# A change to a kernel

A Trainium2 kernel in raw Bass. Each change is traced through the code before it is run; then its result is given, and at the end why.

## The inputs

The reference program's inputs, by name, type and shape:

~~~text
x: float32 [64, 64, 128]
ctx_1024: float32 [64, 64, 128]
mask_BxS2_ik1: int32 [64, 64]
L0_attn_W_qkv: float32 [384, 128]
L0_attn_W_proj: float32 [128, 128]
L0_xattn_Wq: float32 [128, 128]
L0_xattn_bq: float32 [128]
L0_xattn_Wk: float32 [128, 128]
L0_xattn_bk: float32 [128]
L0_xattn_Wv: float32 [128, 128]
L0_xattn_bv: float32 [128]
L0_xattn_Wo: float32 [128, 128]
L0_xattn_bo: float32 [128]
L0_xattn_temperature: float32 [16, 1, 1]
L0_ffn_router_w: float32 [8, 128]
L0_ffn_router_b: float32 [8]
L0_ffn_gate_w: float32 [8, 512, 128]
L0_ffn_up_w: float32 [8, 512, 128]
L0_ffn_down_w: float32 [8, 128, 512]
L1_attn_Wq: float32 [128, 1024]
L1_attn_Wk: float32 [128, 1024]
L1_attn_Wv: float32 [128, 1024]
L1_attn_Wo: float32 [1024, 128]
L1_attn_bo: float32 [128]
L1_ffn_clip_x: float32 [1]
L1_ffn_clip_down: float32 [1]
L1_ffn_w_gate: float32 [352, 128]
L1_ffn_w_up: float32 [352, 128]
L1_ffn_w_down: float32 [128, 352]
~~~

## The kernel

This version passes the check below. Parts that the changes do not touch are left out, as marked.

~~~python
from contextlib import ExitStack
import numpy as np
import concourse.bass as bass
from concourse import mybir
P = 128
B, T, C = 64, 64, 128
NU = B * T // P
H = 16
D0 = C // H
EPS = 1e-5
NEG = -1e30
F32 = mybir.dt.float32
BF16 = mybir.dt.bfloat16
I32 = mybir.dt.int32
# ... lines 15 to 21 left out
    step(0, 0, prev=False, nxt=True)
# ... lines 23 to 29 left out
    step(0, 0, prev=False, nxt=2)
# ... lines 31 to 33 left out
    for blk in range(n_blocks - 3, n_blocks):
        step(blk, blk % 2, prev=True, nxt=min(2, n_blocks - 1 - blk))
    epilogue()
def run_blocks_farther(eng, n_blocks, prologue, step, epilogue):
    prologue()
    step(0, 0, prev=False, nxt=3)
    with eng.Fori(0, n_blocks // 2 - 2) as i:
        step(i * 2 + 1, 1, prev=True, nxt=3)
        step(i * 2 + 2, 0, prev=True, nxt=3)
    for blk in range(n_blocks - 3, n_blocks):
        step(blk, blk % 2, prev=True, nxt=n_blocks - 1 - blk)
    epilogue()
def wait_here(eng, sem, value, passed):
    eng.wait_ge(sem, value)
    eng.sem_inc(passed, 1)
# ... lines 49 to 56 left out
def run_phase(nc, phase, *args, **named):
    with nc.cleanup_on_exit():
        phase(nc, *args, **named)
# ... lines 60 to 65 left out
        block = ctx.enter_context(nc.Block())
        @block.sync
        def _(sp):
            for _, staged, name in narrowed:
                sp.dma_start(staged[:], k.d[name]).then_inc(staged_in, 16)
            sp.dma_start(k.ident[:], k.d["c_ident"]).then_inc(k.loaded, 16)
            sp.dma_start(k.ones_row[:], k.d["c_ones_row"]).then_inc(k.loaded, 16)
            sp.dma_start(k.X[:], k.d["x"].rearrange("(u r) t d -> (r t) u d", r=2)).then_inc(k.loaded, 16)
        @block.vector
        def _(dve):
            dve.wait_ge(staged_in, 16 * len(narrowed))
            for dst, staged, _ in narrowed:
                nc.vector.tensor_copy(dst[:], staged[:])
def narrow_attention_phase(nc, k, cross):
    UB = 4
    NB = NU // UB
    BB = 2 * UB
    TOK = UB * P
# ... lines 84 to 89 left out
    with ExitStack() as ctx:
        def sb(name, shape, dt=F32):
            return ctx.enter_context(nc.sbuf_tensor(f"{n}_{name}", shape, dt))
        def ps(name, shape):
            return ctx.enter_context(nc.psum_tensor(f"{n}_{name}_ps", shape, F32))
        def sem(name):
            return nc.alloc_semaphore(f"{n}_{name}")
        wq = sb("wq", [P, C])
        wk = sb("wk", [P, C])
        wv = sb("wv", [P, 2, C // 2])
        wo = sb("wo", [P, C])
# ... lines 101 to 104 left out
        bias_row = sb("bias_row", [P, C])
# ... lines 106 to 131 left out
        weights = sem("weights")
# ... lines 133 to 166 left out
        passed = sem("passed")
        N_WEIGHTS = 10 if cross else 5
        block = ctx.enter_context(nc.Block())
        def later(number, least):
            return not isinstance(number, int) or number >= least
# ... lines 172 to 174 left out
        def _(sp):
# ... lines 176 to 185 left out
            def prologue():
                load_ctx(0, 0)
                load_ctx(1, 1)
            def step(blk, p, prev, nxt):
                if nxt == 2 and cross:
                    wait_here(sp, v_ps, blk + 1, passed)
                    load_ctx(blk + 2, p)
            run_blocks_far(sp, NB, prologue, step, lambda: None)
        @block.gpsimd
        def _(pool):
# ... lines 196 to 213 left out
            def prologue():
# ... lines 215 to 228 left out
            def step(blk, p, prev, nxt):
                if nxt:
                    spread_k(blk + 1, 1 - p)
                if nxt == 2:
                    power(blk + 2)
                add_bias(blk)
            run_blocks_far(pool, NB, prologue, step, lambda: None)
        @block.tensor
        def _(pe):
# ... lines 238 to 260 left out
            def scores(blk, u, p):
# ... lines 262 to 268 left out
                rows = [slice(64 * r, 64 * r + 64) for r in range(2)]
# ... lines 270 to 311 left out
            def prologue():
                pe.wait_ge(k.loaded, 3 * 16)
                pe.wait_ge(weights, 16 * N_WEIGHTS)
# ... lines 315 to 362 left out
        def _(act):
            def evacuate_xT(nb):
# ... lines 365 to 367 left out
                nc.scalar.activation(xnT[:], G_ps[:], ACT.Copy).then_inc(xnT_ready, 1)
            def evacuate_k(nb):
# ... lines 370 to 374 left out
                else:
                    nc.scalar.activation(KT[:], G_ps[:], ACT.Copy).then_inc(kT_ready, 1)
            def evacuate_q(nb, p):
# ... lines 378 to 383 left out
                else:
                    nc.scalar.activation(QT[:, p, :], G_ps[:], ACT.Copy).then_inc(qT_ready, 1)
# ... lines 386 to 394 left out
            def evacuate_oT(blk):
# ... lines 396 to 398 left out
                nc.scalar.activation(OT[:], G_ps[:], ACT.Copy).then_inc(oT_ready, 1)
            def exponentials(blk, u):
                act.wait_ge(d_ready, blk * UB + u + 1)
                nc.scalar.activation(E[:, u % 2, :], E[:, u % 2, :], ACT.Exp,
                                     scale=1.0 if cross else float(D0) ** -0.5).then_inc(e_ready, 1)
            def evacuate_e(blk, u):
# ... lines 405 to 408 left out
                nc.scalar.activation(ET[:, u % 2, :], ET_ps[:], ACT.Copy).then_inc(et_ready, 1)
            def prologue():
                act.wait_ge(weights, 16 * N_WEIGHTS)
                if cross:
                    act.wait_ge(bias_ps, 1)
                    nc.scalar.activation(bias_row[:], PV_ps[:, 0:C], ACT.Copy).then_inc(bias_ready, 1)
# ... lines 415 to 444 left out
        def _(dve):
            def statistics(nb):
# ... lines 447 to 449 left out
                wait_here(dve, stats_done, nb * 2 + 1, passed)
# ... lines 451 to 454 left out
                nc.vector.tensor_scalar(var_eps[:], mv[:, :, 1], EPS, None, ALU.add).then_inc(var_ready, 1)
# ... lines 456 to 474 left out
            def normalise_o(blk, u, p):
# ... lines 476 to 482 left out
                nc.vector.tensor_tensor(O[:, p, u, :].rearrange("p (j r e) -> p j r e", j=PAIRS, r=2),
                                        pv[:, :, 0:2 * D0].rearrange("p j (r e) -> p j r e", r=2),
                                        rsum[:].rearrange("p (j r) -> p j r", r=2).unsqueeze(3)
                                        .broadcast_to([P, PAIRS, 2, D0]), ALU.mult).then_inc(o_ready, 1)
            def add_residual(blk):
# ... lines 488 to 491 left out
                nc.vector.tensor_tensor(x, G_ps[:].rearrange("p (u c) -> p u c", u=UB), x, ALU.add).then_inc(x_done, 1)
            def prologue():
# ... lines 494 to 496 left out
                dve.wait_ge(weights, 16 * N_WEIGHTS)
                if cross:
                    nc.vector.reciprocal(temp[:], temp[:]).then_inc(q_tables, 1)
                    dve.wait_ge(q_tables, 1)
                    nc.vector.tensor_scalar(qscale[:], temp[:], float(D0) ** -0.5, None, ALU.mult).then_inc(q_tables, 1)
                    dve.wait_ge(q_tables, 2)
                    nc.vector.tensor_scalar(qbias[:], bq[:], qscale[:, 0:1], None, ALU.mult).then_inc(q_tables, 1)
# ... lines 504 to 507 left out
            def step(blk, p, prev, nxt):
                for u in range(UB):
                    if u == 2 and prev:
                        add_residual(blk - 1)
                    if u == 2 and nxt == 2:
                        normalise(blk + 2)
                    if u + LAG < UB or nxt:
                        subtract_max(*ahead(blk, u, p, LAG)[:2])
                    if u == 0 and nxt == 2:
                        statistics(blk + 2)
                    normalise_o(blk, u, p)
            run_blocks_far(dve, NB, prologue, step, lambda: add_residual(NB - 1))
def mixture_phases(nc, k):
    NE = 8
    F = 512
    FC = F // P
    NT = 2 * NU + NE
    d = k.d
    with ExitStack() as ctx:
        def sb(name, shape, dt=F32):
            return ctx.enter_context(nc.sbuf_tensor(f"m0_{name}", shape, dt))
# ... lines 529 to 541 stand in the diff
    NE = 8
    d = k.d
    with ExitStack() as ctx:
        def sb(name, shape, dt=F32):
            return ctx.enter_context(nc.sbuf_tensor(f"r_{name}", shape, dt))
        def sem(name):
            return nc.alloc_semaphore(f"r_{name}")
# ... lines 549 to 570 left out
        passed = sem("passed")
        block = ctx.enter_context(nc.Block())
        def later(blk, least):
            return not isinstance(blk, int) or blk >= least
# ... lines 575 to 581 left out
        def _(sp):
            sp.dma_start(rw[:], d["L0_ffn_router_w"]).then_inc(loaded, 16)
            sp.dma_start(rb[:], d["L0_ffn_router_b"]).then_inc(loaded, 16)
            for w, name in ((gate_w, "gate_w"), (up_w, "up_w"), (down_w, "down_w")):
                sp.dma_start(w[:], d[f"L0_ffn_{name}"]).then_inc(w_loaded, 16)
            def body(blk, p):
                wait_here(sp, xn_ready, blk + 1, passed)
                rows = k.xn_rows[bass.ds(blk * (UB * P), UB * P), :].rearrange("(u t) c -> t u c", t=P)
                sp.dma_start(rows, xn[:, p]).then_inc(kept[p], 16)
            pairs(sp, body)
            for q in kept:
                sp.wait_ge(q, NB // 2 * 16)
        @block.gpsimd
        def _(pool):
            nc.gpsimd.memset(minus_half[:], -0.5).then_inc(setup, 1)
            pool.wait_ge(setup, 1)
            pool.wait_ge(var_ready, 1)
            for blk in range(NB):
                b = slice(blk * UB, (blk + 1) * UB)
                nc.gpsimd.tensor_tensor(rstd[:, b], var_eps[:, b], minus_half[:, b], ALU.pow).then_inc(rstd_ready, 1)
# ... lines 602 to 630 left out
        def _(act):
            def evacuate_xT(blk, p):
# ... lines 633 to 635 left out
                nc.scalar.activation(xnT[:, p, :], T_ps[p][:], ACT.Copy).then_inc(xnT_ready, 1)
            def keep_logits(blk, p):
                act.wait_ge(l_ps, blk + 1)
                nc.scalar.activation(LG[:, bass.ds(blk * UB, UB), :], L_ps[p][:, 0:UB * NE].rearrange("p (u e) -> p u e", e=NE),
                                     ACT.Copy).then_inc(l_ready, 1)
# ... lines 641 to 650 left out
        def _(dve):
            all_statistics(nc, dve, k, stats, mv, var_eps, stats_done, var_ready)
            def body(blk, p):
                dve.wait_ge(rstd_ready, blk + 1)
                if later(blk, 2):
                    dve.wait_ge(xnT_ps, blk - 1)
                    dve.wait_ge(kept[p], blk // 2 * 16)
                for u in range(UB):
                    last = nc.vector.tensor_scalar(xn[:, p, u, :], k.X[:, blk * UB + u, :], mv[:, bass.ds(blk * UB + u, 1), 0:1].rearrange("p o c -> p (o c)"),
                                                   rstd[:, bass.ds(blk * UB + u, 1)],
# ... lines 661 to 667 stand in the diff
    NT = experts.shape[1]
    d = k.d
    with ExitStack() as ctx:
        def sb(name, shape, dt=F32):
            return ctx.enter_context(nc.sbuf_tensor(f"p_{name}", shape, dt))
        def sem(name):
            return nc.alloc_semaphore(f"p_{name}")
        upper = sb("upper", [P, P])
        ones = sb("ones", [P, P])
# ... lines 677 to 683 stand in the diff
        hot = sb("hot", [P, 2, NU, NE])
        rest = sb("rest", [P, NU, NE])
        chosen = sb("chosen", [P, N])
# ... lines 687 to 689 left out
        run = sb("run", [P, 2, N])
        place = sb("place", [P, N])
        count = sb("count", [P, NE])
        tiles_i = sb("tiles_i", [P, NE], I32)
# ... lines 694 to 699 left out
        tile_f = sb("tile_f", [P, 2, NU])
        row_f = sb("row_f", [P, 2, NU])
        row_hot = sb("row_hot", [P, 4, P])
        tile_hot = sb("tile_hot", [P, 4, NT])
        token_ps = ctx.enter_context(nc.psum_tensor("p_token_ps", [P, 512], F32))
# ... lines 705 to 711 left out
        counted = sem("counted")
        hot_ready = sem("hot_ready")
        placed = sem("placed")
        block = ctx.enter_context(nc.Block())
        @block.sync
        def _(sp):
            for dst, name in ((upper, "c_upper"), (ones, "c_ones"), (rank, "c_rank"), (tile_no, "c_tile_no"),
                              (row_no, "c_row_no"), (token_no, "c_token_no")):
                sp.dma_start(dst[:], d[name]).then_inc(loaded, 16)
# ... lines 721 to 738 left out
        def _(act):
            act.wait_ge(delta_ready, 1)
            nc.scalar.activation(ratio[:], delta[:], ACT.Exp).then_inc(ratio_ready, 1)
        @block.vector
        def _(dve):
            steps = [0]
            def chained(ins):
                steps[0] += 1
                ins.then_inc(chain, 1)
                dve.wait_ge(chain, steps[0])
            tt, ts = nc.vector.tensor_tensor, nc.vector.tensor_scalar
# ... lines 750 to 760 left out
            tt(delta[:], best[:, 1], best[:, 0], ALU.subtract).then_inc(delta_ready, 1)
            tt(chosen[:].rearrange("p (u e) -> p u e", e=NE), hot[:, 0], hot[:, 1], ALU.add).then_inc(chosen_ready, 1)
# ... lines 763 to 794 left out
            chained(ts(base[:, 1 - b], base[:, b], float(P), None, ALU.mult))
            chained(tt(place[:].rearrange("p (u e) -> p u e", e=NE), place[:].rearrange("p (u e) -> p u e", e=NE),
                       base[:, 1 - b].unsqueeze(1).broadcast_to([P, NU, NE]), ALU.add))
            for i in range(2):
                chained(tt(picked[:], hot[:, i], place[:].rearrange("p (u e) -> p u e", e=NE), ALU.mult))
                chained(nc.vector.tensor_reduce(slot_f[:, i], picked[:], AX.X, ALU.add))
            chained(nc.vector.tensor_copy(slots[:], slot_f[:]))
            chained(ts(tile_i[:], slots[:], 7, None, ALU.arith_shift_right))
            chained(nc.vector.tensor_copy(tile_f[:], tile_i[:]))
            chained(ts(row_f[:], tile_f[:], -float(P), None, ALU.mult))
            chained(tt(row_f[:], row_f[:], slot_f[:], ALU.add))
            def hot_ones(i, u, q, wait_for):
# ... lines 807 to 813 stand in the diff
            with dve.Fori(1, NU // 4) as i:
                for q in range(4):
                    hot_ones(0, i * 4 + q, q, i * 4 + q - 3)
            with dve.Fori(0, NU // 4) as i:
# ... lines 818 to 828 stand in the diff
        def ps(name):
            return ctx.enter_context(nc.psum_tensor(f"e_{name}_ps", [P, 512], F32))
        def sem(name):
            return nc.alloc_semaphore(f"e_{name}")
        where = sb("where", [P, Q, 1], I32)
        x = sb("x", [P, Q, C])
        xT = sb("xT", [P, 2, P])
        silu = sb("silu", [P, 2, F])
# ... lines 837 to 843 stand in the diff
        Y_ps = [ps(f"Y{i}") for i in range(2)]
        where_ready = sem("where_ready")
        x_in = [sem(f"x_in{i}") for i in range(Q)]
# ... lines 847 to 849 left out
        up_done = sem("up_done")
        silu_ready = sem("silu_ready")
        hT_ready = sem("hT_ready")
# ... lines 853 to 859 stand in the diff
            return not isinstance(t, int) or t >= least
        def tiles(eng, body):
            for j in range(Q):
                body(j, j, NT)
            with eng.Fori(1, NT // Q - 1) as i:
                for j in range(Q):
# ... lines 866 to 880 stand in the diff
                e = nc.scalar.value_load(experts[0:1, bass.ds(t, 1)], min_val=0, max_val=7)
                if later(t, 2):
                    act.wait_ge(up_done, t - 1)
                nc.scalar.activation(gate_here[:, p, :], gate_w[:, bass.ds(e * F, F)], ACT.Copy)
                nc.scalar.activation(up_here[:, p, :], up_w[:, bass.ds(e * F, F)], ACT.Copy).then_inc(w_here, 1)
            act.wait_ge(w_loaded, 48)
            fetch(0, 0)
            fetch(1, 1)
            def body(t, j, left):
                p = j % 2
                if later(t, 2):
                    act.wait_ge(hT_ready, t - 1)
                act.wait_ge(gate_done, t + 1)
                nc.scalar.activation(silu[:, p, :], G_ps[p][:], ACT.Silu).then_inc(silu_ready, 1)
                if left > 2:
                    fetch(t + 2, p)
            tiles(act, body)
        @block.tensor
        def _(pe):
            def turn_x(t, j):
                pe.wait_ge(x_in[j], (t // Q + 1) * 16)
# ... lines 902 to 917 left out
            def down(t, j, e):
                p = j % 2
                pe.wait_ge(hT_ready, t + 1)
                if later(t, 2):
                    pe.wait_ge(y_ready, t - 1)
# ... lines 923 to 926 left out
            pe.wait_ge(w_loaded, 48)
# ... lines 928 to 930 left out
            def body(t, j, left):
                if left > 2:
                    turn_x(t + 2, (j + 2) % Q)
                if left > 1:
                    gate_up(t + 1, (j + 1) % Q)
                if later(t, 1):
                    down(t - 1, (j - 1) % Q, expert_of(t - 1))
            tiles(pe, body)
            down(NT - 1, Q - 1, expert_of(NT - 1))
        @block.vector
        def _(dve):
            def x_turned(t, p):
                dve.wait_ge(xT_done, t + 1)
# ... lines 944 to 954 stand in the diff
            x_turned(1, 1)
            def body(t, j, left):
                p = j % 2
                if left > Q:
                    nc.vector.tensor_copy(where[:, j, :], tokens[:, bass.ds(t + Q, 1)]).then_inc(where_ready, 1)
                if left > 2:
                    x_turned(t + 2, p)
                dve.wait_ge(silu_ready, t + 1)
                dve.wait_ge(up_done, t + 1)
                if later(t, 2):
# ... lines 965 to 981 stand in the diff
    BB = 2 * UB
    TOK = UB * P
    D1 = 64
    G = H // 4
    GH = 4
    ITEMS = NB * G
    SCALE = float(D1) ** -0.5
    n = "a1"
    d = k.d
    with ExitStack() as ctx:
        def sb(name, shape, dt=F32):
            return ctx.enter_context(nc.sbuf_tensor(f"{n}_{name}", shape, dt))
        def ps(name, shape):
# ... lines 995 to 1001 stand in the diff
        wv = sb("wv", [P, G, GH * D1])
        wo = sb("wo", [P, G, 2, C])
        bias_row = sb("bias_row", [P, C])
        cos = sb("cos", [P, T])
        sin = sb("sin", [P, T])
# ... lines 1007 to 1027 left out
        V_ps = VQ_ps[:, 0, :]
        Q_ps = VQ_ps[:, 1, :]
        KE_ps = ps("KE", [P, 512])
        Y_ps = ps("Y", [P, 512])
# ... lines 1032 to 1039 stand in the diff
        rstd_ready = sem("rstd_ready")
        centre_ready = sem("centre_ready")
        xn_ready = sem("xn_ready")
        x_biased = sem("x_biased")
# ... lines 1044 to 1067 left out
        passed = sem("passed")
        N_WEIGHTS = 7
        block = ctx.enter_context(nc.Block())
        def item_at(blk, g):
            return blk + g // G, g % G
        def later(number, least):
            return not isinstance(number, int) or number >= least
        def at_most_all(number):
# ... lines 1076 to 1084 stand in the diff
                if later(nb, 1):
                    pool.wait_ge(xn_ready, nb)
                pool.wait_ge(var_ready, nb + 1)
                nc.gpsimd.tensor_tensor(rstd[:], var_eps[:], minus_half[:], ALU.pow).then_inc(rstd_ready, 1)
            def rotate(dst, src):
                nc.gpsimd.tensor_tensor(dst[:, 0, :], src[:, 0, 0, :], src[:, 1, 1, :], ALU.subtract)
                return nc.gpsimd.tensor_tensor(dst[:, 1, :], src[:, 1, 0, :], src[:, 0, 1, :], ALU.add)
# ... lines 1092 to 1103 left out
            def normalise_e(blk, g):
# ... lines 1105 to 1107 left out
                nc.gpsimd.tensor_tensor(e, e, rsum[:, g % 2, :].unsqueeze(2).broadcast_to([P, GH * UB, T]), ALU.mult)\
                    .then_inc(en_ready, 1)
            def add_bias(blk):
                pool.wait_ge(xn_ready, blk + 1)
# ... lines 1112 to 1131 stand in the diff
                rotate_q(0, 0)
                rotate_k(0, 0)
                rotate_q(0, 1)
                rotate_k(0, 1)
                power(1)
# ... lines 1137 to 1144 stand in the diff
                        power(blk + 2)
                    if g + 3 < G or nxt:
                        rotate_q(*item_at(blk, g + 3))
                    if g + 1 < G or nxt:
# ... lines 1149 to 1156 stand in the diff
        @block.tensor
        def _(pe):
            def transpose_x(nb):
# ... lines 1160 to 1195 left out
            def scores(blk, g):
# ... lines 1197 to 1202 left out
                wait_here(pe, rk_ready, n_ + 1, passed)
# ... lines 1204 to 1208 left out
                for a in range(2):
                    for u in range(UB):
                        for b in range(2):
                            tok = slice((2 * b + u) * T, (2 * b + u + 1) * T)
                            for h in range(GH):
                                rows = slice(32 * h, 32 * h + 32)
# ... lines 1215 to 1224 left out
            def weigh_values(blk, g):
# ... lines 1226 to 1228 left out
                wait_here(pe, pq_ready, at_most_all(n_ + 4), passed)
                for j in range(2):
                    for b in range(2):
                        for u in range(UB):
                            rows = slice(64 * u, 64 * u + 64)
# ... lines 1234 to 1250 left out
            def prologue():
                pe.wait_ge(weights, 16 * N_WEIGHTS)
                transpose_x(0)
                for g in range(3):
                    project_q(0, g)
                    if g == 0:
                        project_v(0, 0)
                    project_k(0, g)
                    if g == 1:
                        scores(0, 0)
# ... lines 1261 to 1285 left out
        def _(act):
# ... lines 1287 to 1294 left out
            def keep_xT(nb):
# ... lines 1296 to 1298 left out
                nc.scalar.activation(xnT_v[:], xnT[:], ACT.Copy).then_inc(xnT_v_ready, 1)
# ... lines 1300 to 1307 left out
            def evacuate_v(blk, g):
# ... lines 1309 to 1312 left out
                nc.scalar.activation(V[:, g % 2].rearrange("p b e -> p (b e)"), V_ps, ACT.Copy).then_inc(v_ready, 1)
# ... lines 1314 to 1316 left out
            def evacuate_e(blk, g):
# ... lines 1318 to 1321 left out
                nc.scalar.activation(ET[:, g % 2, :], KE_ps[:], ACT.Copy).then_inc(et_ready, 1)
            def evacuate_o(blk, g):
                n_ = blk * G + g
                act.wait_ge(pv_ps, n_ + 1)
                if later(n_, 2):
# ... lines 1327 to 1342 stand in the diff
                evacuate_v(0, 0)
                exponentials(0, 0)
# ... lines 1345 to 1352 stand in the diff
                    if later(nxt, 2) and g == 3:
                        normalise(blk + 2)
                    if g + 1 < G or nxt:
# ... lines 1356 to 1361 left out
            run_blocks_farther(act, NB, prologue, step, lambda: None)
        @block.vector
        def _(dve):
# ... lines 1365 to 1371 stand in the diff
                                                          scalar=k.gates[:, i, bass.ds(nb * UB + u, 1)], in1=x,
                                                          op0=ALU.mult, op1=ALU.add)
                last.then_inc(combined, 1)
            def statistics(nb):
                wait_here(dve, combined, nb * 2 + 2, passed)
# ... lines 1377 to 1379 left out
                wait_here(dve, stats_done, nb * 2 + 1, passed)
# ... lines 1381 to 1384 left out
                nc.vector.tensor_scalar(var_eps[:], mv[:, :, 1], EPS, None, ALU.add).then_inc(var_ready, 1)
            def centres(nb):
# ... lines 1387 to 1389 left out
                nc.vector.scalar_tensor_tensor(out=centre[:], in0=mv[:, :, 0], scalar=-1.0, in1=rstd[:],
                                               op0=ALU.mult, op1=ALU.mult).then_inc(centre_ready, 1)
# ... lines 1392 to 1435 left out
            def prologue():
# ... lines 1437 to 1440 left out
                dve.wait_ge(weights, 16 * N_WEIGHTS)
# ... lines 1442 to 1473 left out
def masked_attention_phase(nc, k):
    UB = 4
    NB = NU // UB
    BB = 2 * UB
    TOK = UB * P
    n = "x1"
    d = k.d
    with ExitStack() as ctx:
        def sb(name, shape, dt=F32):
            return ctx.enter_context(nc.sbuf_tensor(f"{n}_{name}", shape, dt))
        def ps(name, shape):
            return ctx.enter_context(nc.psum_tensor(f"{n}_{name}_ps", shape, F32))
        def sem(name):
            return nc.alloc_semaphore(f"{n}_{name}")
# ... lines 1488 to 1527 left out
        passed = sem("passed")
        block = ctx.enter_context(nc.Block())
        def later(blk, least):
            return not isinstance(blk, int) or blk >= least
        @block.sync
        def _(sp):
            sp.dma_start(mask[:], d["mask"]).then_inc(loaded, 16)
            def load_ctx(nb, p):
                if later(nb, 2):
                    wait_here(sp, pv_ps, nb - 1, passed)
                sp.dma_start(ctxT[:, p, :], d["ctxT"][:, bass.ds(nb * TOK, TOK)]).then_inc(ctx_in[p], 16)
                sp.dma_start(ctxK[:, p, :, :], d["ctxK"][:, bass.ds(nb * BB, BB), :]).then_inc(ctx_in[p], 16)
            def step(blk, p, prev, nxt):
                if nxt:
                    load_ctx(blk + 1, 1 - p)
            run_blocks(sp, NB, lambda: load_ctx(0, 0), step, lambda: None)
        @block.gpsimd
        def _(pool):
            nc.gpsimd.memset(minus_half[:], -0.5).then_inc(setup, 1)
            pool.wait_ge(setup, 1)
            pool.wait_ge(var_ready, 1)
            for blk in range(NB):
                b = slice(blk * UB, (blk + 1) * UB)
                nc.gpsimd.tensor_tensor(rstd[:, b], var_eps[:, b], minus_half[:, b], ALU.pow).then_inc(rstd_ready, 1)
        @block.tensor
        def _(pe):
# ... lines 1554 to 1575 left out
            def transpose_e(blk, p):
                if later(blk, 1):
                    pe.wait_ge(et_ready, blk)
                wait_here(pe, en_ready, blk + 1, passed)
# ... lines 1580 to 1582 left out
            def weigh_values(blk, p):
                if later(blk, 1):
                    pe.wait_ge(x_done, blk)
                wait_here(pe, et_ready, blk + 1, passed)
# ... lines 1587 to 1591 left out
            def prologue():
                transpose_x(0, 0)
                transpose_x(1, 1)
                pe.wait_ge(pad_ready, 1)
                scores(0, 0)
            def step(blk, p, prev, nxt):
                if nxt:
                    scores(blk + 1, 1 - p)
                transpose_e(blk, p)
                weigh_values(blk, p)
                if nxt == 2:
                    transpose_x(blk + 2, p)
            run_blocks_far(pe, NB, prologue, step, lambda: None)
        @block.scalar
        def _(act):
            def evacuate_xT(nb, p):
# ... lines 1608 to 1610 left out
                nc.scalar.activation(xnT[:, p, :], xT_ps[:], ACT.Copy).then_inc(xnT_ready, 1)
            def exponentials(nb, p):
                act.wait_ge(d_ready, nb + 1)
                nc.scalar.activation(E[:, p], E[:, p], ACT.Exp, scale=float(C) ** -0.5).then_inc(e_ready, 1)
            def prologue():
                evacuate_xT(0, 0)
                evacuate_xT(1, 1)
                exponentials(0, 0)
            def step(blk, p, prev, nxt):
                act.wait_ge(et_ps, blk + 1)
                if later(blk, 1):
                    act.wait_ge(pv_ps, blk)
                nc.scalar.activation(ET[:], ET_ps[0:T, :], ACT.Copy).then_inc(et_ready, 1)
                if nxt:
                    exponentials(blk + 1, 1 - p)
                if nxt == 2:
                    evacuate_xT(blk + 2, p)
            run_blocks_far(act, NB, prologue, step, lambda: None)
        @block.vector
        def _(dve):
# ... lines 1631 to 1661 left out
            def prologue():
                all_statistics(nc, dve, k, stats, mv, var_eps, stats_done, var_ready)
                dve.wait_ge(loaded, 16)
                nc.vector.tensor_scalar(pad[:], mask[:], 0.0, NEG, ALU.is_equal, ALU.mult).then_inc(pad_ready, 1)
                normalise(0, 0)
                normalise(1, 1)
                subtract_max(0, 0)
            def step(blk, p, prev, nxt):
                normalise_e(blk, p)
                if nxt:
                    subtract_max(blk + 1, 1 - p)
                if nxt == 2:
                    normalise(blk + 2, p)
                add_residual(blk)
# ... lines 1676 to 1678 left out
def quantised_ffn_phase(nc, k):
    UB = 4
    NB = NU // UB
    TOK = UB * P
    I = k.d["L1_ffn_w_down"].shape[1]
# ... lines 1684 to 1687 left out
    with ExitStack() as ctx:
        def sb(name, shape, dt=F32):
            return ctx.enter_context(nc.sbuf_tensor(f"{n}_{name}", shape, dt))
        def ps(name, shape, dt=F32):
            return ctx.enter_context(nc.psum_tensor(f"{n}_{name}_ps", shape, dt))
        def sem(name):
            return nc.alloc_semaphore(f"{n}_{name}")
# ... lines 1695 to 1763 left out
        y_ready = sem("y_ready")
        stored = [sem("stored0"), sem("stored1")]
        passed = sem("passed")
        out_d = k.out.rearrange("(u r) t d -> (r t) u d", r=2)
        block = ctx.enter_context(nc.Block())
        def later(blk, least):
            return not isinstance(blk, int) or blk >= least
# ... lines 1771 to 1777 left out
        def _(sp):
# ... lines 1779 to 1784 left out
            def store(blk, p):
                wait_here(sp, y_ready, blk + 1, passed)
                sp.dma_start(out_d[:, bass.ds(blk * UB, UB), :], y[:, p, :].rearrange("p (u c) -> p u c", c=C))\
                    .then_inc(stored[p], 16)
# ... lines 1789 to 1792 left out
        def _(pool):
# ... lines 1794 to 1804 left out
            for i in range(2):
                pool.wait_ge(local_max, i + 1)
                nc.gpsimd.partition_all_reduce(all_max[:, 2 * i + 1:2 * i + 2], all_max[:, 2 * i:2 * i + 1], P,
                                               bass.bass_isa.ReduceOp.max).then_inc(whole_max, 1)
# ... lines 1809 to 1857 left out
        def _(act):
# ... lines 1859 to 1861 left out
            nc.scalar.activation(wT[:].rearrange("p g n -> p (g n)")[:, 0:4 * P], T_ps[:, 0:4 * P], ACT.Copy).then_inc(wt_ready, 1)
            act.wait_ge(wt_ps, 2)
            nc.scalar.activation(wT[:].rearrange("p g n -> p (g n)")[:, 4 * P:6 * P], T_ps[:, 0:2 * P], ACT.Copy).then_inc(wt_ready, 1)
# ... lines 1865 to 1869 left out
            def up(blk, p):
# ... lines 1871 to 1873 left out
                nc.scalar.activation(xq[:, p, :], tq[:, p, 0:TOK], ACT.Copy, bias=-MAGIC).then_inc(xq_ready, 1)
# ... lines 1875 to 1877 left out
                nc.scalar.activation(xqT[:, p, :], T_ps[:, 0:TOK], ACT.Copy).then_inc(xqT_ready, 1)
# ... lines 1879 to 1887 left out
            def down(blk, p):
# ... lines 1889 to 1891 left out
                nc.scalar.activation(hq[:, p, :], tq[:, p, :], ACT.Copy, bias=-MAGIC).then_inc(hq_ready, 1)
# ... lines 1893 to 1895 left out
        def _(dve):
            step_no = [0]
            def chained(ins):
                step_no[0] += 1
                ins.then_inc(wprep, 1)
                dve.wait_ge(wprep, step_no[0])
# ... lines 1902 to 1932 left out
            def find_scale(i, maxima):
                nc.vector.tensor_reduce(all_max[:, 2 * i:2 * i + 1], maxima[:], AX.X, ALU.max).then_inc(local_max, 1)
                dve.wait_ge(whole_max, i + 1)
                nc.vector.tensor_scalar(scale[:, i:i + 1], all_max[:, 2 * i + 1:2 * i + 2], sig[:, i:i + 1], 1.0 / QMAX,
                                        ALU.mult, ALU.mult).then_inc(scale_steps, 1)
# ... lines 1938 to 1944 left out
            def quantise_x(blk, p):
# ... lines 1946 to 1948 left out
                nc.vector.tensor_scalar(t, XN[:, bass.ds(blk * UB, UB), :].rearrange("p u c -> p (u c)"), inv[:, 0:1], MAGIC,
                                        ALU.mult, ALU.add).then_inc(tq_done, 1)
                dve.wait_ge(tq_done, blk * 2 + 1)
                nc.vector.tensor_scalar(t, t, MAGIC - QMAX - 1.0, MAGIC + QMAX, ALU.max, ALU.min).then_inc(tq_done, 1)
            def hidden(blk, p):
# ... lines 1954 to 1960 left out
                for c in range(NC):
# ... lines 1962 to 1965 left out
                    nc.vector.scalar_tensor_tensor(out=chunk(c), in0=U_ps[r][0:ROWS[c], :],
                                                   scalar=gu_scale[0:ROWS[c], NC + c:NC + c + 1],
                                                   in1=act_g[0:ROWS[c], r, :], op0=ALU.mult, op1=ALU.mult).then_inc(h_done, 1)
# ... lines 1969 to 2000 left out
            def output(blk, p):
                dve.wait_ge(d_ps, blk + 1)
                if later(blk, 2):
                    dve.wait_ge(stored[p], (blk // 2) * 16)
                y3 = y[:, p, :].rearrange("p (u c) -> p u c", c=C)
                nc.vector.tensor_tensor(y3, D_ps[p][:].rearrange("p (u c) -> p u c", c=C),
                                        out_row[:].unsqueeze(1).broadcast_to([P, UB, C]), ALU.mult).then_inc(y_scaled, 1)
                dve.wait_ge(y_scaled, blk + 1)
                nc.vector.tensor_tensor(y3, y3, k.X[:, bass.ds(blk * UB, UB), :], ALU.add).then_inc(y_ready, 1)
# ... lines 2010 to 2020 left out
def decoder_kernel(nc, dram, out):
# ... lines 2022 to 2024 left out
    with ExitStack() as ctx:
        def sb(name, shape, dt=F32):
            return ctx.enter_context(nc.sbuf_tensor(name, shape, dt))
# ... lines 2028 to 2031 left out
        k.causal_keys = sb("causal_keys", [P, 512], BF16)
        k.identb = sb("identb", [P, P], BF16)
        k.of_batch = sb("of_batch", [2, P], BF16)
# ... lines 2035 to 2041 stand in the diff
        run_phase(nc, narrow_attention_phase, k, cross=True)
        mixture_phases(nc, k)
        run_phase(nc, wide_attention_phase, k)
        run_phase(nc, masked_attention_phase, k)
        run_phase(nc, quantised_ffn_phase, k)
def constants():
    t = np.arange(T)
    inv_freq = np.float32(1.0) / np.float32(10000.0) ** (np.arange(0, 64, 2, dtype=np.float32) / np.float32(64))
    angle = inv_freq[:, None] * t.astype(np.float32)[None, :]
    return {
        "c_ident": np.eye(P, dtype=np.float32),
        "c_upper": np.triu(np.ones((P, P), np.float32), 1),
        "c_ones": np.ones((P, P), np.float32),
# ... lines 2055 to 2061 stand in the diff
        "c_causal_keys": np.tile(np.where(t[None, :] > t[:, None], NEG, 0.0), (2, 8)).astype(np.float32),
        "c_cos": np.tile(np.cos(angle), (4, 1)).astype(np.float32),
        "c_sin": np.tile(np.sin(angle), (4, 1)).astype(np.float32),
        "c_of_head": (np.arange(P)[:, None] % 64 // D0 == np.arange(H // 2)[None, :]).astype(np.float32),
    }
def laid_out(inputs):
    a = {name: np.asarray(v) for name, v in inputs.items()}
    f = {"x": a["x"], "ctxT": a["ctx_1024"].reshape(B * T, C).T,
         "ctxK": a["ctx_1024"].transpose(1, 0, 2), "mask": a["mask_BxS2_ik1"].reshape(NU, 2, T).transpose(1, 0, 2).reshape(2, NU * T)}
    for n in ("w_gate", "w_up", "w_down"):
        f[f"L1_ffn_{n}"] = a[f"L1_ffn_{n}"]
    f["L1_ffn_clips"] = np.broadcast_to(np.stack([a["L1_ffn_clip_x"], a["L1_ffn_clip_down"]], 1), (P, 2))
# ... lines 2074 to 2094 left out
    f["L1_attn_bo"] = np.tile(a["L1_attn_bo"].reshape(1, C), (P, 1))
# ... lines 2096 to 2109 left out
~~~

## The check

Each version is built for the chip and then run in the instruction-level simulator with its race detector on. The run must end, and the outputs must be finite and agree with the reference within bounds. A version can fail by a data race, a semaphore race, a deadlock, NaN or inf, wrong values, a read of memory that it has not written, or a refusal by the build. The simulator fills memory that was never written with NaN and refuses most reads of bytes that still belong to an earlier tile.

## Change 1, to the kernel above

~~~diff
--- before.py
+++ after.py
@@ -529,13 +529,14 @@
         LG = sb("LG", [P, NU, NE])
         experts = sb("experts", [1, NT], I32)
         tokens = sb("tokens", [P, NT], I32)
+        targets = sb("targets", [P, NT], I32)
         gate_w = sb("gate_w", [P, NE * F])
         up_w = sb("up_w", [P, NE * F])
         down_w = sb("down_w", [P, NE * F])
         w_loaded = nc.alloc_semaphore("m0_w_loaded")
         run_phase(nc, router_phase, k, LG, gate_w, up_w, down_w, w_loaded)
-        run_phase(nc, plan_phase, k, LG, experts, tokens)
-        run_phase(nc, expert_phase, k, experts, tokens, gate_w, up_w, down_w, w_loaded, NT)
+        run_phase(nc, plan_phase, k, LG, experts, tokens, targets)
+        run_phase(nc, expert_phase, k, experts, tokens, targets, gate_w, up_w, down_w, w_loaded, NT)
 def router_phase(nc, k, LG, gate_w, up_w, down_w, w_loaded):
     UB = 4
     NB = NU // UB
@@ -661,7 +662,7 @@
                                                    ALU.subtract, ALU.mult)
                 last.then_inc(xn_ready, 1)
             pairs(dve, body)
-def plan_phase(nc, k, LG, experts, tokens):
+def plan_phase(nc, k, LG, experts, tokens, targets):
     gates, slots = k.gates, k.slots
     NE = 8
     N = NU * NE
@@ -677,7 +678,9 @@
         rank = sb("rank", [P, NE])
         tile_no = sb("tile_no", [P, NT])
         row_no = sb("row_no", [P, P])
-        token_no = sb("token_no", [P, 1, NU])
+        token_no = sb("token_no", [P, 2, NU])
+        token_f = sb("token_f", [P, NT])
+        second = sb("second", [P, NT])
         best = sb("best", [P, 2, NU])
         eq = sb("eq", [P, NU, NE])
         who = sb("who", [P, 2, NU])
@@ -807,7 +810,7 @@
                 if wait_for is not None:
                     dve.wait_ge(placed, wait_for)
                 ts(row_hot[:, q], row_no[:], row_f[:, i, bass.ds(u, 1)], None, ALU.is_equal)
-                ts(tile_hot[:, q], tile_no[:], tile_f[:, i, bass.ds(u, 1)], token_no[:, 0, bass.ds(u, 1)],
+                ts(tile_hot[:, q], tile_no[:], tile_f[:, i, bass.ds(u, 1)], token_no[:, i, bass.ds(u, 1)],
                    ALU.is_equal, ALU.mult).then_inc(hot_ready, 1)
             for q in range(4):
                 hot_ones(0, q, q, None)
@@ -818,11 +821,16 @@
                 for q in range(4):
                     hot_ones(1, i * 4 + q, q, i * 4 + q + (NU - 3))
             dve.wait_ge(placed, 2 * NU)
-            nc.vector.tensor_copy(tokens[:], token_ps[:, 0:NT])
-def expert_phase(nc, k, experts, tokens, gate_w, up_w, down_w, w_loaded, NT):
+            chained(nc.vector.tensor_copy(token_f[:], token_ps[:, 0:NT]))
+            nc.vector.tensor_copy(targets[:], token_f[:])
+            chained(ts(second[:], token_f[:], float(NU * P + 1), float(-NU * P), ALU.is_ge, ALU.mult))
+            chained(tt(token_f[:], token_f[:], second[:], ALU.add))
+            nc.vector.tensor_scalar(tokens[:], token_f[:], -1.0, 0.0, ALU.add, ALU.max)
+def expert_phase(nc, k, experts, tokens, targets, gate_w, up_w, down_w, w_loaded, NT):
     F = 512
     FC = F // P
     Q = 8
+    YB = 4
     with ExitStack() as ctx:
         def sb(name, shape, dt=F32):
             return ctx.enter_context(nc.sbuf_tensor(f"e_{name}", shape, dt))
@@ -837,7 +845,8 @@
         hT = sb("hT", [P, 2, F])
         gate_here = sb("gate_here", [P, 2, F])
         up_here = sb("up_here", [P, 2, F])
-        y = sb("y", [P, 2, C])
+        y = sb("y", [P, YB, C])
+        target = sb("target", [P, YB, 1], I32)
         xT_ps = ps("xT")
         G_ps = [ps(f"G{i}") for i in range(2)]
         U_ps = [ps(f"U{i}") for i in range(2)]
@@ -853,7 +862,7 @@
         w_here = sem("w_here")
         y_done = sem("y_done")
         y_ready = sem("y_ready")
-        stored = [sem("stored0"), sem("stored1")]
+        stored = [sem(f"stored{i}") for i in range(YB)]
         passed = sem("passed")
         block = ctx.enter_context(nc.Block())
         def later(t, least):
@@ -866,15 +875,6 @@
                     body(i * Q + j, j, NT)
             for j in range(Q):
                 body(NT - Q + j, j, Q - j)
-        @block.sync
-        def _(sp):
-            def body(t, j, left):
-                p = j % 2
-                wait_here(sp, y_ready, t + 1, passed)
-                sp.dma_start(k.slot_out[bass.ds(t * P, P), :], y[:, p, :]).then_inc(stored[p], 16)
-            tiles(sp, body)
-            for q in stored:
-                sp.wait_ge(q, NT // 2 * 16)
         @block.scalar
         def _(act):
             def fetch(t, p):
@@ -944,11 +944,13 @@
                 if later(t, 2):
                     dve.wait_ge(up_done, t - 1)
                 nc.vector.tensor_copy(xT[:, p, :], xT_ps[:, 0:P]).then_inc(xT_ready, 1)
-            def output(t, p):
+            def output(t, j):
+                s = j % YB
+                if later(t, YB):
+                    dve.wait_ge(stored[s], (t // YB) * 16)
+                nc.vector.tensor_copy(target[:, s, :], targets[:, bass.ds(t, 1)])
                 dve.wait_ge(y_done, t + 1)
-                if later(t, 2):
-                    dve.wait_ge(stored[p], (t // 2) * 16)
-                nc.vector.tensor_copy(y[:, p, :], Y_ps[p][:, 0:C]).then_inc(y_ready, 1)
+                nc.vector.tensor_copy(y[:, s, :], Y_ps[j % 2][:, 0:C]).then_inc(y_ready, 1)
             for j in range(Q):
                 nc.vector.tensor_copy(where[:, j, :], tokens[:, j:j + 1]).then_inc(where_ready, 1)
             x_turned(0, 0)
@@ -965,17 +967,31 @@
                     dve.wait_ge(y_done, t - 1)
                 nc.vector.tensor_tensor(hT[:, p, :], U_ps[p][:], silu[:, p, :], ALU.mult).then_inc(hT_ready, 1)
                 if later(t, 1):
-                    output(t - 1, 1 - p)
+                    output(t - 1, (j - 1) % Q)
             tiles(dve, body)
-            output(NT - 1, 1)
+            output(NT - 1, Q - 1)
         @block.gpsimd
         def _(pool):
-            def body(t, j, left):
+            def gather(t, j):
                 wait_here(pool, where_ready, t + 1, passed)
                 nc.gpsimd.indirect_dma_start(
                     out=x[:, j, :], out_offset=None, in_=k.xn_rows,
                     in_offset=bass.IndirectOffsetOnAxis(ap=where[:, j, :], axis=0)).then_inc(x_in[j], 16)
+            def scatter(t, j):
+                s = j % YB
+                wait_here(pool, y_ready, t + 1, passed)
+                nc.gpsimd.indirect_dma_start(
+                    out=k.chosen_out, out_offset=bass.IndirectOffsetOnAxis(ap=target[:, s, :], axis=0),
+                    in_=y[:, s, :], in_offset=None).then_inc(stored[s], 16)
+            def body(t, j, left):
+                gather(t, j)
+                if later(t, Q):
+                    scatter(t - Q, j)
             tiles(pool, body)
+            for j in range(Q):
+                scatter(NT - Q + j, j)
+            for s in range(YB):
+                pool.wait_ge(stored[s], NT // YB * 16)
 def wide_attention_phase(nc, k):
     UB = 2
     NB = NU // UB
@@ -995,7 +1011,6 @@
             return ctx.enter_context(nc.psum_tensor(f"{n}_{name}_ps", shape, F32))
         def sem(name):
             return nc.alloc_semaphore(f"{n}_{name}")
-        where = sb("where", [P, 2, 2, UB], I32)
         expert_rows = sb("expert_rows", [P, 2, 2, UB, C])
         wq = sb("wq", [P, G, 2, P])
         wk = sb("wk", [P, G, 2, P])
@@ -1032,8 +1047,7 @@
         S_ps = ps("S", [P, GH, 512])
         weights = sem("weights")
         setup = sem("setup")
-        where_ready = sem("where_ready")
-        got = [[sem(f"got{p}{i}") for i in range(2)] for p in range(2)]
+        got = [sem("got0"), sem("got1")]
         combined = sem("combined")
         stats_done = sem("stats_done")
         var_ready = sem("var_ready")
@@ -1076,9 +1090,23 @@
             return min(number, ITEMS) if isinstance(number, int) else number
         @block.sync
         def _(sp):
-            for dst, name in [(wq, "L1_attn_wq"), (wk, "L1_attn_wk"), (cos, "c_cos"), (sin, "c_sin"), (wv, "L1_attn_wv"),
-                              (wo, "L1_attn_wo"), (bias_row, "L1_attn_bo")]:
-                sp.dma_start(dst[:], d[name]).then_inc(weights, 16)
+            def load_chosen(nb, p):
+                if later(nb, 2):
+                    wait_here(sp, combined, (nb - 1) * 2, passed)
+                for i in range(2):
+                    rows = k.chosen_out[bass.ds(nb * TOK + (i * NU * P + 1), TOK), :].rearrange("(u t) c -> t u c", t=P)
+                    sp.dma_start(expert_rows[:, p, i], rows).then_inc(got[p], 16)
+            def prologue():
+                load_chosen(0, 0)
+                for dst, name in [(wq, "L1_attn_wq"), (wk, "L1_attn_wk"), (cos, "c_cos"), (sin, "c_sin"), (wv, "L1_attn_wv"),
+                                  (wo, "L1_attn_wo"), (bias_row, "L1_attn_bo")]:
+                    sp.dma_start(dst[:], d[name]).then_inc(weights, 16)
+                load_chosen(1, 1)
+                load_chosen(2, 0)
+            def step(blk, p, prev, nxt):
+                if nxt == 3:
+                    load_chosen(blk + 3, 1 - p)
+            run_blocks_farther(sp, NB, prologue, step, lambda: None)
         @block.gpsimd
         def _(pool):
             def power(nb):
@@ -1112,20 +1140,8 @@
                 x = k.X[:, bass.ds(blk * UB, UB), :]
                 nc.gpsimd.tensor_tensor(x, x, bias_row[:].unsqueeze(1).broadcast_to([P, UB, C]), ALU.add)\
                     .then_inc(x_biased, 1)
-            def gather(nb, j, p):
-                i, u = j // UB, j % UB
-                if j == 0:
-                    if later(nb, 2):
-                        pool.wait_ge(combined, (nb - 1) * 2)
-                    wait_here(pool, where_ready, nb + 1, passed)
-                nc.gpsimd.indirect_dma_start(
-                    out=expert_rows[:, p, i, u, :], out_offset=None, in_=k.slot_out,
-                    in_offset=bass.IndirectOffsetOnAxis(ap=where[:, p, i, u:u + 1], axis=0)).then_inc(got[p][i], 16)
             def prologue():
                 nc.gpsimd.memset(minus_half[:], -0.5).then_inc(setup, 1)
-                for nb in range(2):
-                    for j in range(2 * UB):
-                        gather(nb, j, nb)
                 pool.wait_ge(setup, 1)
                 power(0)
                 pool.wait_ge(weights, 16 * N_WEIGHTS)
@@ -1137,8 +1153,6 @@
                 rotate_q(0, 2)
                 normalise_e(0, 0)
                 rotate_k(0, 2)
-                for j in range(2 * UB):
-                    gather(2, j, 0)
             def step(blk, p, prev, nxt):
                 for g in range(G):
                     if later(nxt, 2) and g == 3:
@@ -1149,8 +1163,6 @@
                         normalise_e(*item_at(blk, g + 1))
                     if g + 3 < G or nxt:
                         rotate_k(*item_at(blk, g + 3))
-                    if nxt == 3:
-                        gather(blk + 3, g, 1 - p)
                     if g == 2:
                         add_bias(blk)
             run_blocks_farther(pool, NB, prologue, step, lambda: None)
@@ -1327,16 +1339,8 @@
                     act.wait_ge(y_ps, n_ - 1)
                 nc.scalar.activation(OT[:, g % 2].rearrange("p u j t -> p u (j t)"), VQ_ps[:, :, 0:2 * P], ACT.Copy)\
                     .then_inc(ot_ready, 1)
-            def slots_of(nb, p):
-                if later(nb, 2):
-                    for i in range(2):
-                        act.wait_ge(got[p][i], (nb // 2) * (16 * UB))
-                nc.scalar.activation(where[:, p], k.slots[:, :, bass.ds(nb * UB, UB)], ACT.Copy).then_inc(where_ready, 1)
             def prologue():
-                slots_of(0, 0)
-                slots_of(1, 1)
                 normalise(0)
-                slots_of(2, 0)
                 act.wait_ge(weights, 16 * N_WEIGHTS)
                 evacuate_xT(0)
                 keep_xT(0)
@@ -1345,8 +1349,6 @@
                 normalise(1)
             def step(blk, p, prev, nxt):
                 for g in range(G):
-                    if nxt == 3 and g == 0:
-                        slots_of(blk + 3, 1 - p)
                     evacuate_e(blk, g)
                     if g + 1 < G or nxt:
                         exponentials(*item_at(blk, g + 1))
@@ -1365,7 +1367,7 @@
             def combine(nb, i, p):
                 if i == 1:
                     wait_here(dve, combined, nb * 2 + 1, passed)
-                dve.wait_ge(got[p][i], (nb // 2 + 1) * (16 * UB))
+                dve.wait_ge(got[p], (nb // 2 + 1) * (16 * 2))
                 for u in range(UB):
                     x = k.X[:, nb * UB + u, :]
                     last = nc.vector.scalar_tensor_tensor(out=x, in0=expert_rows[:, p, i, u, :],
@@ -2035,7 +2037,7 @@
         k.gates = sb("gates", [P, 2, NU])
         k.slots = sb("slots", [P, 2, NU], I32)
         k.xn_rows = nc.dram_tensor("xn_rows", (NU * P, C), F32, kind="Internal").ap()
-        k.slot_out = nc.dram_tensor("slot_out", ((2 * NU + 8) * P, C), F32, kind="Internal").ap()
+        k.chosen_out = nc.dram_tensor("chosen_out", (2 * NU * P + 1, C), F32, kind="Internal").ap()
         k.loaded = nc.alloc_semaphore("shared_loaded")
         run_phase(nc, load_phase, k)
         run_phase(nc, narrow_attention_phase, k, cross=False)
@@ -2055,7 +2057,7 @@
         "c_rank": np.tile(8.0 - np.arange(8, dtype=np.float32), (P, 1)),
         "c_tile_no": np.tile(np.arange(2 * NU + 8, dtype=np.float32), (P, 1)),
         "c_row_no": np.tile(np.arange(P, dtype=np.float32), (P, 1)),
-        "c_token_no": (np.arange(NU)[None, None, :] * P + np.arange(P)[:, None, None]).astype(np.float32),
+        "c_token_no": (1 + np.arange(2 * NU).reshape(1, 2, NU) * P + np.arange(P)[:, None, None]).astype(np.float32),
         "c_of_batch": (np.arange(P)[None, :] // T == np.arange(2)[:, None]).astype(np.float32),
         "c_ones_row": np.ones((1, 512), np.float32),
         "c_causal_queries": np.tile(np.eye(T), (2, 2)).astype(np.float32),
~~~

### Trace

1. The diff, in order.
 - mixture: new `targets` [P, NT] I32, passed to plan and expert phases.
 - plan: `token_no` becomes [P, 2, NU]; new `token_f` and `second`; `tile_hot` takes `token_no[:, i]`; the tail derives `targets` and `tokens`.
 - expert: `y` and `target` have YB=4 slots and `stored` becomes four semaphores. The sync block is removed, `output` takes j, and the pool gathers and scatters into `k.chosen_out`.
 - wide attention: `where`, `where_ready`, `slots_of` and the pool gathers are removed. `got` becomes two semaphores and sync loads `expert_rows` through `load_chosen`.
 - kernel: `slot_out` becomes `chosen_out` (2*NU*P+1, C).
 - constants: `c_token_no` is widened and starts at 1.

2. Numbers. B=T=64 gives NU=32, NU*P=4096 and NT=72. `c_token_no` is `1 + np.arange(2 * NU).reshape(1, 2, NU) * P + np.arange(P)[:, None, None]`, shape (128,2,32), matching the new tile. Choice 0 holds 1..4096 and choice 1 holds 4097..8192. An empty place receives no one-hot product, so its sum is 0. Integers to 8192 are exact in fp32. The matmul lines are left out. `chosen_out` has 8193 rows, so the largest target, 8192, is in bounds.

3. Is `tokens` right? `second` is -4096 where token_f >= 4097, otherwise 0. The sum is 1..4096, or 0 for empty. Then add -1 and max 0 gives 0..4095, with empty places at 0. All operands are SBUF on VectorE except the first copy, which reads PSUM. The `targets` copy reads `token_f` before the in-place `tt`. Between them stands `chained(ts(second...))`, whose wait is met only after a later instruction of the same in-order engine finishes. The read-after-write pairs are each behind a chained wait. This closes.

4. Is `target` written before the scatter reads it? In `output`, `nc.vector.tensor_copy(target[:, s, :], ...)` comes first and the `y` copy follows with `.then_inc(y_ready, 1)`. VectorE is strict FIFO, so the increment at the later copy's completion covers both. Pool waits `y_ready, t + 1`. The slots agree: t=7, j=7 gives s=3; body t=8, j=0 calls output(7, 7), s=3, Y_ps[1]; the last call output(71, 7) has s=3, Y_ps[1]. The scatter in body t=16, j=0 is scatter(8, 0), s=0.

5. Is slot reuse guarded? output(4) waits stored[0] >= 16, set by scatter 0. output(7) waits stored[3] >= 16, set by scatter 3. output(40) waits stored[0] >= 160: scatters 0,4..36 are ten. output(71) waits stored[3] >= 272: seventeen scatters, 3..67. Each semaphore has one DMA in flight, because scatter t needs output(t), which waited for scatter t-4. The last pool wait is 18*16=288, and 72/4=18. No semaphore race here.

6. Does the lag of eight deadlock? output(t) needs scatter(t-4), issued in pool body t+4 after gather(t+4). That gather needs where_ready >= t+5, and `where` for tile t+4 is written in DVE body t-4. For t=4: scatter(0) is in body 8, gather(8) needs the write of DVE body 0, and output(4) is in body 5. For t=68: scatter(64) is in the tail after gather(71), whose index is written in body 63 (the Fori covers 8..63 with left=NT). The loop closes forward. The head has no scatter for t<8, and the tail issues 64..71.

7. Do two scatters write the same DRAM rows with nothing between them? Real assignments have distinct rows: choice and token are unique. Empty places all have target 0. There are 9216 places for 8192 assignments, so 1024 places are empty. The tile sum over eight experts is at most 71 (64 full plus at most 7 extra), so the last tile is always all zeros, and each expert's last tile is usually part empty. Typical routing leaves several empty trailing tiles next to each other.

8. The order of those writes, at 70 and 71: scatter(70) increments stored[2] and scatter(71) stored[3]. Before scatter(71) the pool waits only y_ready >= 72. output(71) waited for stored[3] >= 272, which is scatter(67). No wait between the two issues involves scatter(70)'s completion; its count on stored[2] is awaited only at the end. Scatters 68..71 may all be in flight. The Trainium skill, on DMA, says that two DMAs through one engine or queue are not ordered in their writes and that the completion semaphore is the only ordering. It also says scatter indices must be unique within one DMA, or one writer's data remains. Tile 71 holds 128 copies of index 0.
 If tile 70 also has an empty place, row 0 is written by both, unordered. If tile 70 is full the sum must be exactly 71, which needs nearly every expert's last tile mostly empty; then earlier partial tiles often neighbour a tile within distance three only by chance. With ordinary counts the sum is near 68, so tiles 68..71 overlap on row 0.

9. Does anything depend on row 0? `load_chosen` starts at `nb * TOK + (i * NU * P + 1)`, so the lowest row read is 1. The highest start is 15*256+4097=7937, ending before 8193. The value of row 0 never reaches an output. The conflict therefore cannot cause wrong values, but it remains two unordered writes to the same DRAM bytes.

10. Wide attention loads. NB=16, and `rows` is [128, 2, 128] into `expert_rows[:, p, i]`, matching unit nb*UB+u at partition t. Prologue loads are 0,1,2; step 0 loads 3 into p=1; the Fori (i 0..5, blocks 1..12) loads 4..15; the tail has nxt 2,1,0 and loads none. load(2) waits combined >= 2, block 0's two combines; load(15) waits 28, blocks 0..13. `got[p]` takes 32 per block, and both combines wait (nb//2+1)*32, the full total. The next load on that slot waits for both combines of the previous block, so partial counts cannot mix. load(2) waits behind the weight loads but needs only combine 0, fed by load(0), issued first.

11. Removed blocks. The sync store's waits on y_ready move to the pool. The removed `slots_of` waits on `got` served only `where`. `k.slots` is still used in the plan. Rows 1..8192 are each written once, since every assignment has a place. The pool's last four waits cover every scatter before the phase ends. SBUF growth is under 3 KiB.

12. Weighing. Indexing, counts, slot reuse and the loader close. What remains is step 8: up to four scatters in flight share dump row 0 with no completion wait between them. The race detector covers DRAM, and a conservative footprint for an indirect output would also make neighbouring scatters conflict. The forecast is a data race in the expert phase. The doubt is whether the detector resolves indirect writes from one queue in this way; if it does not, the values should come out right.

Verdict before the run: it fails with a data race (chance of passing: 42 in 100).

### Result

The version failed with a data race.

~~~text
RaceCondition: Single-core race (core 0)
WRITE(chosen_out) without proper synchronization with prior op WRITE(chosen_out) that updates e_stored3 to 272, but this WRITE only waited on e_stored3 >= 256 since its last clear or decrement (16 increments before that are not counted). Both are SDMA packets (numbered per (queue, engine) ring, over the whole run, in the order their producers registered them): prior is packets on SWDGE queue 0 (qPoolDynamic) engines 1,2,3,4,5,6,7,8,9,10,11,12,13,14,15 (#139 on engine 0); current is packets on SWDGE queue 0 (qPoolDynamic) engines 0,1,2,3,4,5,6,7,8,9,10,11,12,13,14,15 (#140 on engine 0): the two [cut]
Prior Instruction I-7761 :  PL DMACopy out=[dt.float32@chosen_out_set:[[128, 8193], [1, 128]]] in=[dt.float32@e_y_set+384:[[512, 128], [1, 128]], dt.int32@e_target_set+3:[[4, 128], [1, 1]], R[Pool_last_index_7759]] queue=qPoolDynamic mode=Copy oob_is_err=True cce_op=AluOpType.bypass single_packet=False ant_dge_precooked=False  update:S[e_stored3]+=16
Current Instruction I-7766 :  PL DMACopy out=[dt.float32@chosen_out_set:[[128, 8193], [1, 128]]] in=[dt.float32@e_y_set:[[512, 128], [1, 128]], dt.int32@e_target_set:[[4, 128], [1, 1]], R[Pool_last_index_7764]] queue=qPoolDynamic mode=Copy oob_is_err=True cce_op=AluOpType.bypass single_packet=False ant_dge_precooked=False  update:S[e_stored0]+=16
~~~

## Trying a fix

Step 8 found this fault. The prior write is scatter(67), which takes `e_stored3` to 272; the current one is scatter(68), on `e_stored0`. The quoted wait for 256 is output(67)'s and covers only scatter(63). The message is cut after "the two".

~~~diff
--- before.py
+++ after.py
@@ -980,4 +980,5 @@
             def scatter(t, j):
                 s = j % YB
+                pool.wait_ge(stored[(s - 1) % YB], (t + YB - 1) // YB * 16)
                 wait_here(pool, y_ready, t + 1, passed)
                 nc.gpsimd.indirect_dma_start(
~~~

Each scatter now waits for the full count of the scatter before it. Scatter(68) waits `stored[3]` >= (68 + 3) // 4 * 16 = 272, and scatter(0) waits for 0. The next increment of that semaphore is issued after the wait, so no count can mix, and an issued scatter needs nothing further from the pool. What remains is the repeated index 0 inside one scatter, which the run had likely already met without a report, and any fault in the wide attention phase. Chance of passing: 84 in 100.

The patched version passed the check.

The pass confirms that a completion wait on the preceding scatter closes the race; the patched version was not run on a chip. The patch cures the fault. It gives up all overlap between scatters, also where two tiles share no row, and holds back the pool's later gathers. "covers only scatter(63)" is too narrow: 256 counts the sixteen scatters 3, 7, ..., 63.

## Why change 1 failed

The deciding rule is in the Trainium skill's DMA page: one queue does not order the writes of two DMAs, and only the full completion count does. Before the change each store went to its own P rows of `slot_out`, from `t * P`, so two stores in flight could not meet.

On a chip the unordered row is harmless to the result by the code, since `load_chosen` starts at row `i * NU * P + 1` or later, so never at row 0. Repeats of index 0 inside one scatter, against the page's uniqueness rule, stay in the patched version; their effect on a chip is not run.

The trace in hindsight. The forecast was right. Step 8 decided it, with step 7's empty places. Step 8 took tiles 70 and 71 as its example; the reported pair is 67 and 68, with the same missing wait.

The result settles step 12's doubt: the detector does check indirect writes from one queue. It names 67 and 68, not the equally unordered scatters 0 and 1, which fits real row overlap better than the conservative footprint step 12 allowed for; this is likely, not proved. Steps 2 and 11 rested on left-out matmul and routing lines, and step 8's "the sum is near 68" was a guess about the inputs. Step 8 also treats a full tile 70 as possible. If each expert's places are rounded up to whole tiles, as step 7 takes it, that case cannot occur. A sum of 71 leaves 71 * 128 - 8192 = 896 of those places empty, and the seven experts other than the one in tile 70 can leave at most 7 * 127 = 889. So tiles 70 and 71 always share row 0. The patched version keeps the dump row.

To carry over. When a plain store to disjoint rows becomes an indirect scatter with a shared dump row, check that each scatter is ordered, by its own wait or through another engine's, after the full completion of every earlier one that may hit that row. Per-slot semaphores waited for only at slot reuse do not order neighbouring scatters of different slots.
